# A change to a kernel

A Trainium2 kernel in raw Bass. Each change is traced through the code before it is run; then its result is given, and at the end why.

## The inputs

From the reference program:

~~~python
kernel_name = 'mk_cond_resid_d2_seqx_r4_5b225a'
~~~

The reference program's inputs, by name, type and shape:

~~~text
x: float32 [2, 1024, 256]
cond_1024: float32 [2, 256]
L0_cond_base_layer: float32 [256, 256]
L0_cond_w1: float32 [256, 256]
L0_cond_b1: float32 [256]
L0_cond_w2: float32 [256, 4096]
L0_cond_b2: float32 [4096]
L0_cond_ln_g: float32 [256]
L0_cond_ln_b: float32 [256]
L1_cond_Wx: float32 [256, 256]
L1_cond_Wh: float32 [256, 256]
L1_cond_b: float32 [256]
~~~

## The kernel

This version passes the check below.

~~~python
from contextlib import ExitStack
import numpy as np
import concourse.bass as bass
from concourse import mybir
F32, F16 = mybir.dt.float32, mybir.dt.float16
ACT, ALU = mybir.ActivationFunctionType, mybir.AluOpType
P = 128
NB = 2
T = 1024
D = 256
NM = D // P
RANK = 8
COLS = NM * NB
BLOCK = 32
HALF = BLOCK // 2
NBLOCK = T // BLOCK
PAIRS = HALF // 2
SCALE = 256.0
LN_EPS = 1e-5
A, B = 0, 1
def cond_recurrence(nc, x, cond, base, w1, b1, w2, b2, ln_g, ln_b, wx, wh, b, out):
    ctx = ExitStack()
    with ctx:
        def sb(name, shape, dt=F32):
            return ctx.enter_context(nc.sbuf_tensor(name, shape, dt))
        def pb(name, shape, dt=F32):
            return ctx.enter_context(nc.psum_tensor(name, shape, dt))
        def sem(name):
            return ctx.enter_context(nc.semaphore(name))
        ident = sb("ident", [P, P])
        ident16 = sb("ident16", [P, P], F16)
        wh_f = sb("wh_f", [P, NM, D])
        wx_f = sb("wx_f", [P, NM, D])
        base_f = sb("base_f", [P, NM, D])
        w1_f = sb("w1_f", [P, NM, D])
        w2_f = sb("w2_f", [P, NM, 2 * D * RANK])
        wh_s = sb("wh_s", [P, 2, NM, D], F16)
        wx_s = sb("wx_s", [P, 2, NM, D], F16)
        lay_f = sb("lay_f", [P, NB, NM, D])
        lay_s = sb("lay_s", [P, 2, NB, NM, D], F16)
        b_row = sb("b_row", [1, D])
        b_rest = sb("b_rest", [1, D])
        b_parts = sb("b_parts", [1, 3, D], F16)
        b_w = sb("b_w", [3, D], F16)
        ones = sb("ones", [3, PAIRS * NB], F16)
        cond_r = sb("cond_r", [NB, D])
        cond_n = sb("cond_n", [NB, D])
        cond_c = sb("cond_c", [P, COLS])
        stats = sb("stats", [NB, 6])
        mv = sb("mv", [NB, 2])
        veps = sb("veps", [NB, 1])
        rstd = sb("rstd", [NB, 2])
        warm = sb("warm", [NB, 1])
        vec_r = sb("vec_r", [3 * NM, P])
        vec_c = sb("vec_c", [P, 3, NM])
        ae = sb("ae", [P, NM, NB])
        hid = sb("hid", [P, NM, NB])
        hid_s = sb("hid_s", [P, NM, 2, NB], F16)
        w2_s = sb("w2_s", [P, 2, NM, 2 * D * RANK], F16)
        ab_sum = sb("ab_sum", [P, 4, RANK, NB])
        b2_c = sb("b2_c", [P, 4, RANK])
        ab_f = sb("ab_f", [P, 4, NB, RANK])
        ab_st = sb("ab_st", [P, 4, NB, 4, RANK], F16)
        ab_t = sb("ab_t", [NB * 4 * RANK, 4, P], F16)
        x_in = sb("x_in", [P, P])
        x_f = sb("x_f", [P, BLOCK, NM, NB])
        x_s = sb("x_s", [P, 2, BLOCK, NM, NB], F16)
        y_new = sb("y_new", [P, BLOCK, NM, NB])
        y_cur = sb("y_cur", [P, BLOCK, NM, NB])
        y_s = sb("y_s", [P, 2, BLOCK, NM, NB], F16)
        h_f = sb("h_f", [P, BLOCK, COLS])
        h_hi = sb("h_hi", [P, 2, NM, NB], F16)
        h_lo = sb("h_lo", [P, 2, NM, NB], F16)
        o_sum = sb("o_sum", [P, HALF * COLS])
        o_row = sb("o_row", [HALF * COLS, P])
        acc = [[pb(f"acc{half}{par}", [P, 512]) for par in range(2)] for half in range(2)]
        p_x = pb("p_x", [P, 512])
        p_y = pb("p_y", [P, 512])
        p_o = pb("p_o", [P, 512])
        p_ab = pb("p_ab", [P, 4 * P], F16)
        s_cond, s_vec, s_w1, s_b2, s_base = sem("s_cond"), sem("s_vec"), sem("s_w1"), sem("s_b2"), sem("s_base")
        s_w2 = [sem(f"s_w2_{n}") for n in range(4 * NM)]
        s_wh, s_wx, s_b, s_bw = sem("s_wh"), sem("s_wx"), sem("s_b"), sem("s_bw")
        s_ident = sem("s_ident")
        s_ones = sem("s_ones")
        s_hi = sem("s_hi")
        s_split = sem("s_split")
        s_bparts = sem("s_bparts")
        s_var = sem("s_var")
        s_sqrt = sem("s_sqrt")
        s_norm = sem("s_norm")
        s_turn0 = sem("s_turn0")
        s_condc = sem("s_condc")
        s_vecc = sem("s_vecc")
        s_ae = sem("s_ae")
        s_hmm = sem("s_hmm")
        s_hid = sem("s_hid")
        s_hidhi = sem("s_hidhi")
        s_w2hi = sem("s_w2hi")
        s_w2lo = sem("s_w2lo")
        s_abcol = sem("s_abcol")
        s_abst = sem("s_abst")
        s_abt = sem("s_abt")
        s_abts = sem("s_abts")
        s_lmm = sem("s_lmm")
        s_lay = sem("s_lay")
        s_layhi = sem("s_layhi")
        s_layer = sem("s_layer")
        s_link = sem("s_link")
        s_sum = [sem("s_sumA"), sem("s_sumB")]
        s_hhi = [sem("s_hhiA"), sem("s_hhiB")]
        s_hf = [sem("s_hfA"), sem("s_hfB")]
        s_hlo = [sem("s_hloA"), sem("s_hloB")]
        s_xload = sem("s_xload")
        s_xfree = sem("s_xfree")
        s_xturn = sem("s_xturn")
        s_xsplit = sem("s_xsplit")
        s_ymm = sem("s_ymm")
        s_ysplit = sem("s_ysplit")
        s_osum = sem("s_osum")
        s_oturn = sem("s_oturn")
        s_orow = sem("s_orow")
        s_store = sem("s_store")
        s_ofree = sem("s_ofree")
        s_own = sem("s_own")
        W2_PIECES = [(q, k) for q in range(4) for k in range(NM)]
        def tile_of_ab(q):
            return slice(q * P * RANK, (q + 1) * P * RANK)
        x_rows = x.rearrange("b t (m p) -> t m b p", p=P)
        out_rows = out.rearrange("b t (m p) -> t m b p", p=P)
        cols = lambda ap: ap.rearrange("p t m b -> p (t m b)")
        def take(eng, s, n):
            eng.wait_ge(s, n)
            eng.sem_clear(s)
        PARTS = [(0, 0), (1, 0), (0, 1), (1, 1)]
        LAYER = [(bb, mo, ki, pw, px) for bb in range(NB) for mo in range(NM) for ki in range(NM) for pw, px in PARTS]
        INPUT = [(par, mo, ki, pw, py) for par in range(2)
                 for mo, ki, pw, py in [(mo, None, 0, 0) for mo in range(NM)]
                 + [(mo, ki, pw, py) for mo in range(NM) for ki in range(NM) for pw, py in PARTS]]
        PAUSES = 4
        block = ctx.enter_context(nc.Block())
        @block.sync
        def _(sync):
            sync.dma_start(cond_r[:, :], cond).then_inc(s_cond, 16)
            for n, v in enumerate((ln_g, ln_b, b1)):
                sync.dma_start(vec_r[n * NM:(n + 1) * NM, :], v.rearrange("(m p) -> m p", p=P)).then_inc(s_vec, 16)
            sync.dma_start(w1_f[:, :, :], w1.rearrange("(k p) n -> p k n", p=P)).then_inc(s_w1, 16)
            for n, (q, k) in enumerate(W2_PIECES):
                sync.dma_start(w2_f[:, k, tile_of_ab(q)], w2[k * P:(k + 1) * P, tile_of_ab(q)]).then_inc(s_w2[n], 16)
            sync.dma_start(base_f[:, :, :], base.rearrange("(k p) n -> p k n", p=P)).then_inc(s_base, 16)
            sync.dma_start(x_in[:, :], x_rows[0:BLOCK]).then_inc(s_xload, 16)
            sync.dma_start(wh_f[:, :, :], wh.rearrange("(k p) n -> p k n", p=P)).then_inc(s_wh, 16)
            sync.dma_start(wx_f[:, :, :], wx.rearrange("(k p) n -> p k n", p=P)).then_inc(s_wx, 16)
            sync.wait_ge(s_xfree, 1)
            sync.dma_start(x_in[:, :], x_rows[BLOCK:2 * BLOCK]).then_inc(s_xload, 16)
            sync.sem_inc(s_ofree, 1)
            def store(q, t0, more=True):
                sync.wait_ge(s_orow, q + 1)
                sync.dma_start(out_rows[t0], o_row[:, :]).then_inc(s_store, 16)
                sync.wait_ge(s_store, (q + 1) * 16)
                if more:
                    sync.sem_inc(s_ofree, 1)
            with sync.Fori(0, NBLOCK - 2) as i:
                sync.wait_ge(s_xfree, i + 2)
                sync.dma_start(x_in[:, :], x_rows[bass.ds((i + 2) * BLOCK, BLOCK)]).then_inc(s_xload, 16)
                for half in range(2):
                    store(i * 2 + half, bass.ds(i * BLOCK + half * HALF, HALF))
            for q in range(2 * (NBLOCK - 2), 2 * NBLOCK):
                store(q, slice(q * HALF, (q + 1) * HALF), more=q < 2 * NBLOCK - 1)
        @block.gpsimd
        def _(pool):
            nc.gpsimd.memset(ident[:, :], 0.0).then_inc(s_ident, 1)
            nc.gpsimd.memset(ident16[:, :], 0.0).then_inc(s_ident, 1)
            nc.gpsimd.memset(ones[:, :], 1.0).then_inc(s_ones, 1)
            pool.wait_ge(s_ident, 2)
            for e in (ident, ident16):
                nc.gpsimd.affine_select(out=e[:, :], in_=e[:, :], compare_op=ALU.not_equal, fill=1.0,
                                        base=0, pattern=[[-1, P]], channel_multiplier=1).then_inc(s_ident, 1)
            pool.dma_start(b_row[:, :], b.rearrange("(a n) -> a n", a=1)).then_inc(s_b, 16)
            pool.dma_start(b2_c[:, :, :], b2.rearrange("(q p r) -> p q r", q=4, r=RANK)).then_inc(s_b2, 16)
            def step(n, ins):
                ins.then_inc(s_bparts, 1)
                pool.wait_ge(s_bparts, n)
            pool.wait_ge(s_b, 16)
            step(1, nc.gpsimd.tensor_scalar(b_row[:, :], b_row[:, :], SCALE, None, ALU.mult))
            step(2, nc.gpsimd.tensor_copy(b_parts[:, 0, :], b_row[:, :]))
            step(3, nc.gpsimd.tensor_sub(b_rest[:, :], b_row[:, :], b_parts[:, 0, :]))
            step(4, nc.gpsimd.tensor_copy(b_parts[:, 1, :], b_rest[:, :]))
            step(5, nc.gpsimd.tensor_sub(b_parts[:, 2, :], b_rest[:, :], b_parts[:, 1, :]))
            pool.dma_start(b_w[:, :], b_parts[0:1, :, :]).then_inc(s_bw, 16)
        @block.tensor
        def _(pe):
            def turn_x():
                take(pe, s_xload, 16)
                nc.tensor.transpose(p_x[:, 0:P], x_in[:, :], ident[:, :]).then_inc(s_xturn, 1)
            def turn_out():
                take(pe, s_osum, 1)
                nc.tensor.transpose(p_o[0:HALF * COLS, 0:P], o_sum[:, :], ident[:, :]).then_inc(s_oturn, 1)
            def layer_products(todo):
                py = p_y[:, 0:P].rearrange("p (t m b) -> p t m b", m=NM, b=NB)
                for bb, mo, ki, pw, px in todo:
                    last = nc.tensor.matmul(py[:, :, mo, bb], lay_s[:, pw, bb, ki, mo * P:(mo + 1) * P],
                                            x_s[:, px, :, ki, bb], start=(bb, mo, ki, pw, px) == LAYER[0],
                                            stop=True, skip_group_check=True)
                return last
            def input_products(half, todo):
                for par, mo, ki, pw, py in todo:
                    dst = acc[half][par][:, 0:PAIRS * COLS].rearrange("p (t m b) -> p t m b", m=NM, b=NB)[:, :, mo, :]
                    out_channels = slice(mo * P, (mo + 1) * P)
                    if ki is None:
                        nc.tensor.matmul(dst, b_w[:, out_channels], ones[:, :], start=mo == 0, stop=True,
                                         skip_group_check=True)
                    else:
                        t0 = half * HALF + par
                        nc.tensor.matmul(dst, wx_s[:, pw, ki, out_channels], y_s[:, py, t0:t0 + HALF - 1:2, ki, :],
                                         start=False, stop=True, skip_group_check=True)
            def share(todo, k):
                n = len(todo) // PAUSES
                return todo[k * n:(k + 1) * n]
            def chain_step(half, u):
                par = u % 2
                dst = acc[half][par][:, (u // 2) * COLS:(u // 2 + 1) * COLS]
                pe.wait_ge(s_hhi[half], u + 1)
                for pw in (1, 0):
                    for mo in reversed(range(NM)):
                        for ki in reversed(range(NM)):
                            nc.tensor.matmul(dst[:, mo * NB:(mo + 1) * NB], wh_s[:, pw, ki, mo * P:(mo + 1) * P],
                                             h_hi[:, par, ki, :], start=False, stop=True, skip_group_check=True)
                pe.wait_ge(s_hlo[half], u + 1)
                for mo in range(NM):
                    for ki in range(NM):
                        last = nc.tensor.matmul(dst[:, mo * NB:(mo + 1) * NB], wh_s[:, 0, ki, mo * P:(mo + 1) * P],
                                                h_lo[:, par, ki, :], start=False, stop=True, skip_group_check=True)
                last.then_inc(s_sum[half], 1)
            def half_a(first=False):
                for u in range(HALF):
                    chain_step(A, u)
                    if first and u == 0:
                        input_products(A, INPUT[len(INPUT) // 2:])
                    if not first and u == 1:
                        turn_out()
                    if 2 <= u < 2 + PAUSES:
                        input_products(B, share(INPUT, u - 2))
                pe.sem_clear(s_hhi[A])
                pe.sem_clear(s_hlo[A])
            def half_b(last=False):
                for u in range(HALF):
                    chain_step(B, u)
                    if u == 1:
                        turn_out()
                    if last:
                        continue
                    if u == 0:
                        turn_x()
                    if u == 4:
                        take(pe, s_xsplit, 1)
                    if 4 <= u < 4 + PAUSES:
                        product = layer_products(share(LAYER, u - 4))
                    if u == 3 + PAUSES:
                        product.then_inc(s_ymm, 1)
                    if u == HALF - PAUSES:
                        take(pe, s_ysplit, 1)
                    if u >= HALF - PAUSES:
                        input_products(A, share(INPUT, u - (HALF - PAUSES)))
                pe.sem_clear(s_hhi[B])
                pe.sem_clear(s_hlo[B])
            pe.wait_ge(s_ident, 4)
            pe.wait_ge(s_cond, 16)
            for k in range(NM):
                nc.tensor.transpose(p_x[:, k * NB:(k + 1) * NB], cond_r[:, k * P:(k + 1) * P], ident[0:NB, 0:NB])
            pe.wait_ge(s_vec, 48)
            nc.tensor.transpose(p_x[:, 64:64 + 3 * NM], vec_r[:, :], ident[0:3 * NM, 0:3 * NM]).then_inc(s_turn0, 1)
            pe.wait_ge(s_norm, 1)
            for k in range(NM):
                last = nc.tensor.transpose(p_y[:, k * NB:(k + 1) * NB], cond_n[:, k * P:(k + 1) * P],
                                           ident[0:NB, 0:NB])
            last.then_inc(s_turn0, 1)
            pe.wait_ge(s_ae, 1)
            pe.wait_ge(s_w1, 16)
            for mo in range(NM):
                for k in range(NM):
                    last = nc.tensor.matmul(p_o[:, mo * NB:(mo + 1) * NB], w1_f[:, k, mo * P:(mo + 1) * P],
                                            ae[:, k, :], start=k == 0, stop=k == NM - 1)
            last.then_inc(s_hmm, 1)
            pe.wait_ge(s_hid, 1)
            for n, (q, k) in enumerate(W2_PIECES):
                if n == 6:
                    turn_x()
                for pw, ready in ((0, s_w2hi), (1, s_w2lo)):
                    pe.wait_ge(ready, n + 1)
                    for r in range(RANK):
                        c = 64 + (q * RANK + r) * 2 * NB
                        w = w2_s[:, pw, k, tile_of_ab(q)].rearrange("p (d r) -> p r d", r=RANK)
                        last = nc.tensor.matmul(p_y[:, c:c + 2 * NB], w[:, r, :],
                                                hid_s[:, k].rearrange("p s b -> p (s b)"),
                                                start=n == 0 and pw == 0 and r == 0, stop=True, skip_group_check=True)
            last.then_inc(s_abcol, 1)
            pe.wait_ge(s_abst, 1)
            for q in range(4):
                last = nc.tensor.transpose(p_ab[0:NB * 4 * RANK, q * P:(q + 1) * P],
                                           ab_st[:, q].rearrange("p b s r -> p (b s r)"), ident16[:, :])
            last.then_inc(s_abt, 1)
            pe.wait_ge(s_abts, 1)
            for bb in range(NB):
                rows = slice(bb * 4 * RANK, (bb + 1) * 4 * RANK)
                for k in range(NM):
                    last = nc.tensor.matmul(acc[A][bb][:, k * D:(k + 1) * D], ab_t[rows, k, :],
                                            ab_t[rows, 2:4, :].rearrange("p k d -> p (k d)"), start=k == 0, stop=True,
                                            skip_group_check=True)
                last.then_inc(s_lmm, 1)
            take(pe, s_xsplit, 1)
            for bb in range(NB):
                pe.wait_ge(s_layer, bb + 1)
                product = layer_products([p for p in LAYER if p[0] == bb])
            product.then_inc(s_ymm, 1)
            take(pe, s_ysplit, 1)
            pe.wait_ge(s_split, 2)
            pe.wait_ge(s_bw, 16)
            pe.wait_ge(s_ones, 1)
            input_products(A, INPUT[:len(INPUT) // 2])
            half_a(first=True)
            with pe.Fori(0, NBLOCK - 1):
                half_b()
                half_a()
            half_b(last=True)
            turn_out()
        @block.scalar
        def _(act):
            def give_h(n, src, func, scale, last=False):
                half, par, slot = (n // HALF) % 2, n % 2, (n - 1) % BLOCK
                if not last:
                    nc.scalar.activation(h_hi[:, par].rearrange("p m b -> p (m b)"), src, func,
                                         scale=scale).then_inc(s_hhi[half], 1)
                nc.scalar.activation(h_f[:, slot, :], src, func, scale=scale).then_inc(s_hf[half], 1)
            def half_block(half, last=False):
                for u in range(HALF):
                    act.wait_ge(s_sum[half], u + 1)
                    give_h(half * HALF + u + 1, acc[half][u % 2][:, (u // 2) * COLS:(u // 2 + 1) * COLS],
                           ACT.Tanh, 1.0 / SCALE, last=last and u == HALF - 1)
                act.sem_clear(s_sum[half])
            act.wait_ge(s_var, 1)
            nc.scalar.activation(rstd[:, 1:2], veps[:, :], ACT.Sqrt).then_inc(s_sqrt, 1)
            nc.scalar.activation(warm[:, :], veps[:, :], ACT.Gelu)
            act.wait_ge(s_hmm, 1)
            act.wait_ge(s_vecc, 1)
            for m in range(NM):
                for dst in (hid_s[:, m, 0, :], hid[:, m, :]):
                    last = nc.scalar.activation(dst, p_o[:, m * NB:(m + 1) * NB], ACT.Gelu, bias=vec_c[:, 2, m:m + 1])
            last.then_inc(s_hidhi, 1)
            def high(dst, src, s):
                act.wait_ge(s, 16)
                nc.scalar.activation(dst[:, 0].rearrange("p k n -> p (k n)"),
                                     src[:, :, :].rearrange("p k n -> p (k n)"), ACT.Copy,
                                     scale=SCALE).then_inc(s_hi, 1)
            for n, (q, k) in enumerate(W2_PIECES):
                act.wait_ge(s_w2[n], 16)
                nc.scalar.copy(w2_s[:, 0, k, tile_of_ab(q)], w2_f[:, k, tile_of_ab(q)]).then_inc(s_w2hi, 1)
            high(wh_s, wh_f, s_wh)
            high(wx_s, wx_f, s_wx)
            for bb in range(NB):
                act.wait_ge(s_lay, bb + 1)
                nc.scalar.copy(lay_s[:, 0, bb].rearrange("p k n -> p (k n)"),
                               lay_f[:, bb].rearrange("p k n -> p (k n)")).then_inc(s_layhi, 1)
            act.wait_ge(s_condc, 1)
            give_h(0, cond_c[:, :], ACT.Copy, 1.0)
            half_block(A)
            with act.Fori(0, NBLOCK - 1):
                half_block(B)
                half_block(A)
            half_block(B, last=True)
        @block.vector
        def _(dve):
            def split_x_high():
                take(dve, s_xturn, 1)
                nc.vector.tensor_copy(cols(x_f[:, :, :, :]), p_x[:, 0:P]).then_inc(s_xfree, 1)
                nc.vector.tensor_copy(cols(x_s[:, 0]), p_x[:, 0:P]).then_inc(s_own, 1)
            def split_x_low():
                dve.wait_ge(s_own, 1)
                nc.vector.tensor_sub(cols(x_s[:, 1]), p_x[:, 0:P], cols(x_s[:, 0])).then_inc(s_xsplit, 1)
            def finish_y():
                take(dve, s_ymm, 1)
                nc.vector.scalar_tensor_tensor(cols(y_new[:, :, :, :]), cols(x_f[:, :, :, :]), 2.0, p_y[:, 0:P],
                                               ALU.mult, ALU.add).then_inc(s_own, 1)
            def split_y_high():
                dve.wait_ge(s_own, 2)
                nc.vector.tensor_copy(cols(y_s[:, 0]), cols(y_new[:, :, :, :])).then_inc(s_own, 1)
            def split_y_low():
                take(dve, s_own, 3)
                nc.vector.tensor_sub(cols(y_s[:, 1]), cols(y_new[:, :, :, :]), cols(y_s[:, 0])).then_inc(s_ysplit, 1)
            def keep_y():
                nc.vector.tensor_copy(cols(y_cur[:, :, :, :]), cols(y_new[:, :, :, :])).then_inc(s_own, 1)
                take(dve, s_own, 1)
            def sum_out(half):
                steps = slice(half * HALF, (half + 1) * HALF)
                nc.vector.tensor_add(o_sum[:, :], cols(y_cur[:, steps]),
                                     h_f[:, steps, :].rearrange("p t c -> p (t c)")).then_inc(s_osum, 1)
            def row_out():
                take(dve, s_oturn, 1)
                take(dve, s_ofree, 1)
                nc.vector.tensor_copy(o_row[:, :], p_o[0:HALF * COLS, 0:P]).then_inc(s_orow, 1)
            def chain_step(half, u):
                par, slot = u % 2, (half * HALF + u - 1) % BLOCK
                dve.wait_ge(s_hf[half], u + 1)
                nc.vector.tensor_sub(h_lo[:, par].rearrange("p m b -> p (m b)"), h_f[:, slot, :],
                                     h_hi[:, par].rearrange("p m b -> p (m b)")).then_inc(s_hlo[half], 1)
            def half_a(first=False):
                for u in range(HALF):
                    chain_step(A, u)
                    if first:
                        continue
                    if u == 0:
                        sum_out(B)
                    if u == 2:
                        keep_y()
                    if u == 3:
                        row_out()
                dve.sem_clear(s_hf[A])
            def half_b(last=False):
                for u in range(HALF):
                    chain_step(B, u)
                    if u == 0:
                        sum_out(A)
                    if u == 3:
                        row_out()
                    if last:
                        continue
                    if u == 1:
                        split_x_high()
                    if u == 2:
                        split_x_low()
                    if u == 8:
                        finish_y()
                    if u == 9:
                        split_y_high()
                    if u == 10:
                        split_y_low()
                dve.sem_clear(s_hf[B])
            count = [0]
            def linked(ins):
                count[0] += 1
                ins.then_inc(s_link, 1)
                dve.wait_ge(s_link, count[0])
            dve.wait_ge(s_cond, 16)
            linked(nc.vector.bn_stats(stats[:, :], cond_r[:, :]))
            linked(nc.vector.bn_aggr(mv[:, :], stats[:, :]))
            linked(nc.vector.tensor_scalar(veps[:, :], mv[:, 1:2], LN_EPS, None, ALU.add))
            dve.sem_inc(s_var, 1)
            dve.wait_ge(s_sqrt, 1)
            linked(nc.vector.reciprocal(rstd[:, 0:1], rstd[:, 1:2]))
            linked(nc.vector.tensor_scalar(rstd[:, 1:2], rstd[:, 0:1], rstd[:, 0:1], veps[:, 0:1], ALU.mult, ALU.mult))
            linked(nc.vector.tensor_scalar(rstd[:, 1:2], rstd[:, 1:2], -0.5, 1.5, ALU.mult, ALU.add))
            linked(nc.vector.tensor_mul(rstd[:, 0:1], rstd[:, 0:1], rstd[:, 1:2]))
            nc.vector.tensor_scalar(cond_n[:, :], cond_r[:, :], mv[:, 0:1], rstd[:, 0:1],
                                    ALU.subtract, ALU.mult).then_inc(s_norm, 1)
            dve.wait_ge(s_turn0, 1)
            nc.vector.tensor_copy(cond_c[:, :], p_x[:, 0:COLS]).then_inc(s_condc, 1)
            nc.vector.tensor_copy(vec_c[:, :, :].rearrange("p v m -> p (v m)"),
                                  p_x[:, 64:64 + 3 * NM]).then_inc(s_vecc, 1)
            dve.wait_ge(s_vecc, 1)
            dve.wait_ge(s_turn0, 2)
            for k in range(NM):
                last = nc.vector.tensor_scalar(ae[:, k, :], p_y[:, k * NB:(k + 1) * NB], vec_c[:, 0, k:k + 1],
                                               vec_c[:, 1, k:k + 1], ALU.mult, ALU.add)
            last.then_inc(s_ae, 1)
            dve.wait_ge(s_hidhi, 1)
            nc.vector.tensor_sub(hid_s[:, :, 1, :], hid[:, :, :], hid_s[:, :, 0, :]).then_inc(s_hid, 1)
            def low(dst, src, n):
                dve.wait_ge(s_hi, n + 1)
                nc.vector.scalar_tensor_tensor(
                    dst[:, 1].rearrange("p k n -> p (k n)"), src[:, :, :].rearrange("p k n -> p (k n)"), SCALE,
                    dst[:, 0].rearrange("p k n -> p (k n)"), ALU.mult, ALU.subtract).then_inc(s_split, 1)
            for n, (q, k) in enumerate(W2_PIECES):
                dve.wait_ge(s_w2hi, n + 1)
                nc.vector.tensor_sub(w2_s[:, 1, k, tile_of_ab(q)], w2_f[:, k, tile_of_ab(q)],
                                     w2_s[:, 0, k, tile_of_ab(q)]).then_inc(s_w2lo, 1)
            split_x_high()
            split_x_low()
            dve.wait_ge(s_b2, 16)
            dve.wait_ge(s_abcol, 1)
            pab = p_y[:, 64:64 + 4 * RANK * 2 * NB].rearrange("p (c s b) -> p s c b", s=2, b=NB)
            linked(nc.vector.tensor_add(ab_sum[:, :, :, :].rearrange("p q r b -> p (q r) b"), pab[:, 1],
                                        b2_c[:, :, :].rearrange("p q r -> p (q r)").unsqueeze(2)
                                        .broadcast_to([P, 4 * RANK, NB])))
            for bb in range(NB):
                last = nc.vector.tensor_add(ab_f[:, :, bb, :], ab_sum[:, :, :, bb],
                                            pab[:, 0, :, bb].rearrange("p (q r) -> p q r", r=RANK))
            linked(last)
            for ab, (hi, lo) in enumerate(((slice(0, 2), slice(2, 4)), (slice(0, 4, 2), slice(1, 4, 2)))):
                q = slice(2 * ab, 2 * ab + 2)
                st = ab_st[:, q].rearrange("p q b s r -> p (q b) s r")
                full = ab_f[:, q].rearrange("p q b r -> p (q b) r").unsqueeze(2).broadcast_to([P, 2 * NB, 2, RANK])
                linked(nc.vector.tensor_copy(st[:, :, hi, :], full))
                last = nc.vector.tensor_sub(st[:, :, lo, :], full, st[:, :, hi, :])
            last.then_inc(s_abst, 1)
            low(wh_s, wh_f, 0)
            dve.wait_ge(s_abt, 1)
            nc.vector.tensor_copy(ab_t[:, :, :].rearrange("p q d -> p (q d)"),
                                  p_ab[0:NB * 4 * RANK, :]).then_inc(s_abts, 1)
            low(wx_s, wx_f, 1)
            dve.wait_ge(s_base, 16)
            for bb in range(NB):
                dve.wait_ge(s_lmm, bb + 1)
                nc.vector.tensor_add(lay_f[:, bb].rearrange("p k n -> p (k n)"),
                                     base_f[:, :, :].rearrange("p k n -> p (k n)"), acc[A][bb][:, :]).then_inc(s_lay, 1)
            for bb in range(NB):
                dve.wait_ge(s_layhi, bb + 1)
                nc.vector.tensor_sub(lay_s[:, 1, bb].rearrange("p k n -> p (k n)"),
                                     lay_f[:, bb].rearrange("p k n -> p (k n)"),
                                     lay_s[:, 0, bb].rearrange("p k n -> p (k n)")).then_inc(s_layer, 1)
            finish_y()
            split_y_high()
            split_y_low()
            keep_y()
            half_a(first=True)
            with dve.Fori(0, NBLOCK - 1):
                half_b()
                half_a()
            half_b(last=True)
            dve.wait_ge(s_hf[A], 1)
            sum_out(B)
            row_out()
def kernel(x, cond_1024, L0_cond_base_layer, L0_cond_w1, L0_cond_b1, L0_cond_w2, L0_cond_b2, L0_cond_ln_g,
           L0_cond_ln_b, L1_cond_Wx, L1_cond_Wh, L1_cond_b):
    import concourse.bacc as bacc
    from concourse.bass_utils import run_bass_kernel_spmd
    ins = dict(x=x, cond=cond_1024, base=L0_cond_base_layer, w1=L0_cond_w1, b1=L0_cond_b1, w2=L0_cond_w2,
               b2=L0_cond_b2, ln_g=L0_cond_ln_g, ln_b=L0_cond_ln_b, wx=L1_cond_Wx, wh=L1_cond_Wh, b=L1_cond_b)
    nc = bacc.Bacc("TRN2", target_bir_lowering=False, num_devices=1)
    arrays, args = {}, {}
    for name, a in ins.items():
        a = np.ascontiguousarray(a)
        arrays[f"{name}_dram"] = a
        args[name] = nc.dram_tensor(f"{name}_dram", a.shape, mybir.dt.from_np(a.dtype), kind="ExternalInput").ap()
    args["out"] = nc.dram_tensor("out_dram", (NB, T, D), F32, kind="ExternalOutput").ap()
    cond_recurrence(nc, **args)
    r = run_bass_kernel_spmd(nc, [arrays], core_ids=[0])
    return r.results[0]["out_dram"]
~~~

## The check

Each version is built for the chip and then run in the instruction-level simulator with its race detector on. The run must end, and the outputs must be finite and agree with the reference within bounds. A version can fail by a data race, a semaphore race, a deadlock, NaN or inf, wrong values, a read of memory that it has not written, or a refusal by the build. The simulator fills memory that was never written with NaN and refuses most reads of bytes that still belong to an earlier tile.

## Change 1, to the kernel above

~~~diff
--- before.py
+++ after.py
@@ -42,7 +42,7 @@
         b_rest = sb("b_rest", [1, D])
         b_parts = sb("b_parts", [1, 3, D], F16)
         b_w = sb("b_w", [3, D], F16)
-        ones = sb("ones", [3, PAIRS * NB], F16)
+        ones = sb("ones", [3, HALF * NB], F16)
         cond_r = sb("cond_r", [NB, D])
         cond_n = sb("cond_n", [NB, D])
         cond_c = sb("cond_c", [P, COLS])
@@ -69,15 +69,15 @@
         y_cur = sb("y_cur", [P, BLOCK, NM, NB])
         y_s = sb("y_s", [P, 2, BLOCK, NM, NB], F16)
         h_f = sb("h_f", [P, BLOCK, COLS])
-        h_hi = sb("h_hi", [P, 2, NM, NB], F16)
+        h_pre = sb("h_pre", [P, 2, NM, NB], F16)
+        h_rnd = sb("h_rnd", [P, 2, NM, NB], F16)
         h_lo = sb("h_lo", [P, 2, NM, NB], F16)
         o_sum = sb("o_sum", [P, HALF * COLS])
         o_row = sb("o_row", [HALF * COLS, P])
         acc = [[pb(f"acc{half}{par}", [P, 512]) for par in range(2)] for half in range(2)]
-        p_x = pb("p_x", [P, 512])
+        pre = [pb(f"pre{half}", [P, 512]) for half in range(2)]
+        p_xo = pb("p_xo", [P, 512])
         p_y = pb("p_y", [P, 512])
-        p_o = pb("p_o", [P, 512])
-        p_ab = pb("p_ab", [P, 4 * P], F16)
         s_cond, s_vec, s_w1, s_b2, s_base = sem("s_cond"), sem("s_vec"), sem("s_w1"), sem("s_b2"), sem("s_base")
         s_w2 = [sem(f"s_w2_{n}") for n in range(4 * NM)]
         s_wh, s_wx, s_b, s_bw = sem("s_wh"), sem("s_wx"), sem("s_b"), sem("s_bw")
@@ -108,7 +108,9 @@
         s_layer = sem("s_layer")
         s_link = sem("s_link")
         s_sum = [sem("s_sumA"), sem("s_sumB")]
-        s_hhi = [sem("s_hhiA"), sem("s_hhiB")]
+        s_presum = [sem("s_presumA"), sem("s_presumB")]
+        s_hpre = [sem("s_hpreA"), sem("s_hpreB")]
+        s_hrnd = [sem("s_hrndA"), sem("s_hrndB")]
         s_hf = [sem("s_hfA"), sem("s_hfB")]
         s_hlo = [sem("s_hloA"), sem("s_hloB")]
         s_xload = sem("s_xload")
@@ -134,10 +136,12 @@
             eng.sem_clear(s)
         PARTS = [(0, 0), (1, 0), (0, 1), (1, 1)]
         LAYER = [(bb, mo, ki, pw, px) for bb in range(NB) for mo in range(NM) for ki in range(NM) for pw, px in PARTS]
-        INPUT = [(par, mo, ki, pw, py) for par in range(2)
-                 for mo, ki, pw, py in [(mo, None, 0, 0) for mo in range(NM)]
-                 + [(mo, ki, pw, py) for mo in range(NM) for ki in range(NM) for pw, py in PARTS]]
-        PAUSES = 4
+        PRODUCTS = [(mo, None, 0, 0) for mo in range(NM)] + [(mo, ki, pw, py) for mo in range(NM) for ki in range(NM)
+                                                             for pw, py in PARTS]
+        PRE = 2
+        INPUT = [(slot, *product) for slot in (0, PRE, 1) for product in PRODUCTS]
+        BEFORE = 2 * len(PRODUCTS)
+        TILES = [(mo, ki) for mo in range(NM) for ki in range(NM)]
         block = ctx.enter_context(nc.Block())
         @block.sync
         def _(sync):
@@ -192,10 +196,10 @@
         def _(pe):
             def turn_x():
                 take(pe, s_xload, 16)
-                nc.tensor.transpose(p_x[:, 0:P], x_in[:, :], ident[:, :]).then_inc(s_xturn, 1)
+                nc.tensor.transpose(p_xo[:, 0:P], x_in[:, :], ident[:, :]).then_inc(s_xturn, 1)
             def turn_out():
                 take(pe, s_osum, 1)
-                nc.tensor.transpose(p_o[0:HALF * COLS, 0:P], o_sum[:, :], ident[:, :]).then_inc(s_oturn, 1)
+                nc.tensor.transpose(p_xo[0:HALF * COLS, 0:P], o_sum[:, :], ident[:, :]).then_inc(s_oturn, 1)
             def layer_products(todo):
                 py = p_y[:, 0:P].rearrange("p (t m b) -> p t m b", m=NM, b=NB)
                 for bb, mo, ki, pw, px in todo:
@@ -204,72 +208,86 @@
                                             stop=True, skip_group_check=True)
                 return last
             def input_products(half, todo):
-                for par, mo, ki, pw, py in todo:
-                    dst = acc[half][par][:, 0:PAIRS * COLS].rearrange("p (t m b) -> p t m b", m=NM, b=NB)[:, :, mo, :]
+                for slot, mo, ki, pw, py in todo:
+                    if slot == PRE:
+                        dst, n, t = pre[half], HALF, slice(half * HALF, (half + 1) * HALF)
+                    else:
+                        dst, n, t = acc[half][slot], PAIRS, slice(half * HALF + slot, half * HALF + slot + HALF - 1, 2)
+                    dst = dst[:, 0:n * COLS].rearrange("p (t m b) -> p t m b", m=NM, b=NB)[:, :, mo, :]
                     out_channels = slice(mo * P, (mo + 1) * P)
                     if ki is None:
-                        nc.tensor.matmul(dst, b_w[:, out_channels], ones[:, :], start=mo == 0, stop=True,
+                        nc.tensor.matmul(dst, b_w[:, out_channels], ones[:, 0:n * NB], start=mo == 0, stop=True,
                                          skip_group_check=True)
                     else:
-                        t0 = half * HALF + par
-                        nc.tensor.matmul(dst, wx_s[:, pw, ki, out_channels], y_s[:, py, t0:t0 + HALF - 1:2, ki, :],
+                        nc.tensor.matmul(dst, wx_s[:, pw, ki, out_channels], y_s[:, py, t, ki, :],
                                          start=False, stop=True, skip_group_check=True)
-            def share(todo, k):
-                n = len(todo) // PAUSES
+            def share(todo, n, k):
                 return todo[k * n:(k + 1) * n]
-            def chain_step(half, u):
+            def chain_step(half, u, last=False):
                 par = u % 2
-                dst = acc[half][par][:, (u // 2) * COLS:(u // 2 + 1) * COLS]
-                pe.wait_ge(s_hhi[half], u + 1)
-                for pw in (1, 0):
-                    for mo in reversed(range(NM)):
-                        for ki in reversed(range(NM)):
-                            nc.tensor.matmul(dst[:, mo * NB:(mo + 1) * NB], wh_s[:, pw, ki, mo * P:(mo + 1) * P],
-                                             h_hi[:, par, ki, :], start=False, stop=True, skip_group_check=True)
+                full = acc[half][par][:, (u // 2) * COLS:(u // 2 + 1) * COLS].rearrange("p (m b) -> p m b", b=NB)
+                early = pre[half][:, u * COLS:(u + 1) * COLS].rearrange("p (m b) -> p m b", b=NB)
+                def onto(dst, pw, mo, ki, h):
+                    return nc.tensor.matmul(dst[:, mo, :], wh_s[:, pw, ki, mo * P:(mo + 1) * P], h[:, par, ki, :],
+                                            start=False, stop=True, skip_group_check=True)
+                pe.wait_ge(s_hpre[half], u + 1)
+                for mo, ki in TILES:
+                    onto(full, 1, mo, ki, h_pre)
+                for mo, ki in TILES[:3]:
+                    onto(full, 0, mo, ki, h_pre)
+                if not last:
+                    pe.wait_ge(s_hrnd[half], u + 1)
+                    for mo, ki in TILES:
+                        done = onto(early, 0, mo, ki, h_rnd)
+                    done.then_inc(s_presum[half], 1)
+                for mo, ki in TILES[3:]:
+                    onto(full, 0, mo, ki, h_pre)
                 pe.wait_ge(s_hlo[half], u + 1)
-                for mo in range(NM):
-                    for ki in range(NM):
-                        last = nc.tensor.matmul(dst[:, mo * NB:(mo + 1) * NB], wh_s[:, 0, ki, mo * P:(mo + 1) * P],
-                                                h_lo[:, par, ki, :], start=False, stop=True, skip_group_check=True)
-                last.then_inc(s_sum[half], 1)
-            def half_a(first=False):
+                for mo, ki in TILES:
+                    done = onto(full, 0, mo, ki, h_lo)
+                done.then_inc(s_sum[half], 1)
+            def half_a(first=False, last=False):
                 for u in range(HALF):
                     chain_step(A, u)
                     if first and u == 0:
-                        input_products(A, INPUT[len(INPUT) // 2:])
+                        input_products(A, INPUT[BEFORE:])
                     if not first and u == 1:
                         turn_out()
-                    if 2 <= u < 2 + PAUSES:
-                        input_products(B, share(INPUT, u - 2))
-                pe.sem_clear(s_hhi[A])
+                    if 2 <= u < 8:
+                        input_products(B, share(INPUT, 9, u - 2))
+                    if last:
+                        continue
+                    if u == 8:
+                        turn_x()
+                    if u == 12:
+                        take(pe, s_xsplit, 1)
+                    if u >= 12:
+                        product = layer_products(share(LAYER, 8, u - 12))
+                if not last:
+                    product.then_inc(s_ymm, 1)
+                pe.sem_clear(s_hpre[A])
+                pe.sem_clear(s_hrnd[A])
                 pe.sem_clear(s_hlo[A])
             def half_b(last=False):
                 for u in range(HALF):
-                    chain_step(B, u)
+                    chain_step(B, u, last=last and u == HALF - 1)
                     if u == 1:
                         turn_out()
                     if last:
                         continue
-                    if u == 0:
-                        turn_x()
-                    if u == 4:
-                        take(pe, s_xsplit, 1)
-                    if 4 <= u < 4 + PAUSES:
-                        product = layer_products(share(LAYER, u - 4))
-                    if u == 3 + PAUSES:
-                        product.then_inc(s_ymm, 1)
-                    if u == HALF - PAUSES:
+                    if u == 6:
                         take(pe, s_ysplit, 1)
-                    if u >= HALF - PAUSES:
-                        input_products(A, share(INPUT, u - (HALF - PAUSES)))
-                pe.sem_clear(s_hhi[B])
+                    if 6 <= u < 12:
+                        input_products(A, share(INPUT, 9, u - 6))
+                pe.sem_clear(s_hpre[B])
+                pe.sem_clear(s_hrnd[B])
                 pe.sem_clear(s_hlo[B])
             pe.wait_ge(s_ident, 4)
             pe.wait_ge(s_cond, 16)
             for k in range(NM):
-                nc.tensor.transpose(p_x[:, k * NB:(k + 1) * NB], cond_r[:, k * P:(k + 1) * P], ident[0:NB, 0:NB])
+                nc.tensor.transpose(p_xo[:, k * NB:(k + 1) * NB], cond_r[:, k * P:(k + 1) * P], ident[0:NB, 0:NB])
             pe.wait_ge(s_vec, 48)
-            nc.tensor.transpose(p_x[:, 64:64 + 3 * NM], vec_r[:, :], ident[0:3 * NM, 0:3 * NM]).then_inc(s_turn0, 1)
+            nc.tensor.transpose(p_xo[:, 64:64 + 3 * NM], vec_r[:, :], ident[0:3 * NM, 0:3 * NM]).then_inc(s_turn0, 1)
             pe.wait_ge(s_norm, 1)
             for k in range(NM):
                 last = nc.tensor.transpose(p_y[:, k * NB:(k + 1) * NB], cond_n[:, k * P:(k + 1) * P],
@@ -279,7 +297,7 @@
             pe.wait_ge(s_w1, 16)
             for mo in range(NM):
                 for k in range(NM):
-                    last = nc.tensor.matmul(p_o[:, mo * NB:(mo + 1) * NB], w1_f[:, k, mo * P:(mo + 1) * P],
+                    last = nc.tensor.matmul(p_xo[:, 256 + mo * NB:256 + (mo + 1) * NB], w1_f[:, k, mo * P:(mo + 1) * P],
                                             ae[:, k, :], start=k == 0, stop=k == NM - 1)
             last.then_inc(s_hmm, 1)
             pe.wait_ge(s_hid, 1)
@@ -297,8 +315,9 @@
             last.then_inc(s_abcol, 1)
             pe.wait_ge(s_abst, 1)
             for q in range(4):
-                last = nc.tensor.transpose(p_ab[0:NB * 4 * RANK, q * P:(q + 1) * P],
-                                           ab_st[:, q].rearrange("p b s r -> p (b s r)"), ident16[:, :])
+                last = nc.tensor.matmul(pre[A][0:NB * 4 * RANK, q * P:(q + 1) * P],
+                                        ab_st[:, q].rearrange("p b s r -> p (b s r)"), ident16[:, :],
+                                        start=q == 0, stop=True, skip_group_check=True)
             last.then_inc(s_abt, 1)
             pe.wait_ge(s_abts, 1)
             for bb in range(NB):
@@ -317,26 +336,37 @@
             pe.wait_ge(s_split, 2)
             pe.wait_ge(s_bw, 16)
             pe.wait_ge(s_ones, 1)
-            input_products(A, INPUT[:len(INPUT) // 2])
+            input_products(A, INPUT[:BEFORE])
             half_a(first=True)
-            with pe.Fori(0, NBLOCK - 1):
+            with pe.Fori(0, NBLOCK - 2):
                 half_b()
                 half_a()
+            half_b()
+            half_a(last=True)
             half_b(last=True)
             turn_out()
         @block.scalar
         def _(act):
+            def give_pre(n, src, func, scale):
+                nc.scalar.activation(h_pre[:, n % 2].rearrange("p m b -> p (m b)"), src, func,
+                                     scale=scale).then_inc(s_hpre[(n // HALF) % 2], 1)
             def give_h(n, src, func, scale, last=False):
-                half, par, slot = (n // HALF) % 2, n % 2, (n - 1) % BLOCK
+                half = (n // HALF) % 2
+                nc.scalar.activation(h_f[:, (n - 1) % BLOCK, :], src, func, scale=scale).then_inc(s_hf[half], 1)
                 if not last:
-                    nc.scalar.activation(h_hi[:, par].rearrange("p m b -> p (m b)"), src, func,
-                                         scale=scale).then_inc(s_hhi[half], 1)
-                nc.scalar.activation(h_f[:, slot, :], src, func, scale=scale).then_inc(s_hf[half], 1)
+                    nc.scalar.activation(h_rnd[:, n % 2].rearrange("p m b -> p (m b)"), src, func,
+                                         scale=scale).then_inc(s_hrnd[half], 1)
             def half_block(half, last=False):
                 for u in range(HALF):
+                    final = last and u == HALF - 1
+                    n = half * HALF + u + 1
+                    if not final:
+                        act.wait_ge(s_presum[half], u + 1)
+                        give_pre(n, pre[half][:, u * COLS:(u + 1) * COLS], ACT.Tanh, 1.0 / SCALE)
                     act.wait_ge(s_sum[half], u + 1)
-                    give_h(half * HALF + u + 1, acc[half][u % 2][:, (u // 2) * COLS:(u // 2 + 1) * COLS],
-                           ACT.Tanh, 1.0 / SCALE, last=last and u == HALF - 1)
+                    give_h(n, acc[half][u % 2][:, (u // 2) * COLS:(u // 2 + 1) * COLS], ACT.Tanh, 1.0 / SCALE,
+                           last=final)
+                act.sem_clear(s_presum[half])
                 act.sem_clear(s_sum[half])
             act.wait_ge(s_var, 1)
             nc.scalar.activation(rstd[:, 1:2], veps[:, :], ACT.Sqrt).then_inc(s_sqrt, 1)
@@ -345,7 +375,7 @@
             act.wait_ge(s_vecc, 1)
             for m in range(NM):
                 for dst in (hid_s[:, m, 0, :], hid[:, m, :]):
-                    last = nc.scalar.activation(dst, p_o[:, m * NB:(m + 1) * NB], ACT.Gelu, bias=vec_c[:, 2, m:m + 1])
+                    last = nc.scalar.activation(dst, p_xo[:, 256 + m * NB:256 + (m + 1) * NB], ACT.Gelu, bias=vec_c[:, 2, m:m + 1])
             last.then_inc(s_hidhi, 1)
             def high(dst, src, s):
                 act.wait_ge(s, 16)
@@ -362,6 +392,7 @@
                 nc.scalar.copy(lay_s[:, 0, bb].rearrange("p k n -> p (k n)"),
                                lay_f[:, bb].rearrange("p k n -> p (k n)")).then_inc(s_layhi, 1)
             act.wait_ge(s_condc, 1)
+            give_pre(0, cond_c[:, :], ACT.Copy, 1.0)
             give_h(0, cond_c[:, :], ACT.Copy, 1.0)
             half_block(A)
             with act.Fori(0, NBLOCK - 1):
@@ -372,11 +403,11 @@
         def _(dve):
             def split_x_high():
                 take(dve, s_xturn, 1)
-                nc.vector.tensor_copy(cols(x_f[:, :, :, :]), p_x[:, 0:P]).then_inc(s_xfree, 1)
-                nc.vector.tensor_copy(cols(x_s[:, 0]), p_x[:, 0:P]).then_inc(s_own, 1)
+                nc.vector.tensor_copy(cols(x_f[:, :, :, :]), p_xo[:, 0:P]).then_inc(s_xfree, 1)
+                nc.vector.tensor_copy(cols(x_s[:, 0]), p_xo[:, 0:P]).then_inc(s_own, 1)
             def split_x_low():
                 dve.wait_ge(s_own, 1)
-                nc.vector.tensor_sub(cols(x_s[:, 1]), p_x[:, 0:P], cols(x_s[:, 0])).then_inc(s_xsplit, 1)
+                nc.vector.tensor_sub(cols(x_s[:, 1]), p_xo[:, 0:P], cols(x_s[:, 0])).then_inc(s_xsplit, 1)
             def finish_y():
                 take(dve, s_ymm, 1)
                 nc.vector.scalar_tensor_tensor(cols(y_new[:, :, :, :]), cols(x_f[:, :, :, :]), 2.0, p_y[:, 0:P],
@@ -397,23 +428,28 @@
             def row_out():
                 take(dve, s_oturn, 1)
                 take(dve, s_ofree, 1)
-                nc.vector.tensor_copy(o_row[:, :], p_o[0:HALF * COLS, 0:P]).then_inc(s_orow, 1)
+                nc.vector.tensor_copy(o_row[:, :], p_xo[0:HALF * COLS, 0:P]).then_inc(s_orow, 1)
             def chain_step(half, u):
                 par, slot = u % 2, (half * HALF + u - 1) % BLOCK
                 dve.wait_ge(s_hf[half], u + 1)
                 nc.vector.tensor_sub(h_lo[:, par].rearrange("p m b -> p (m b)"), h_f[:, slot, :],
-                                     h_hi[:, par].rearrange("p m b -> p (m b)")).then_inc(s_hlo[half], 1)
-            def half_a(first=False):
+                                     h_pre[:, par].rearrange("p m b -> p (m b)")).then_inc(s_hlo[half], 1)
+            def half_a(first=False, last=False):
                 for u in range(HALF):
                     chain_step(A, u)
-                    if first:
+                    if not first:
+                        if u == 0:
+                            sum_out(B)
+                        if u == 2:
+                            keep_y()
+                        if u == 3:
+                            row_out()
+                    if last:
                         continue
-                    if u == 0:
-                        sum_out(B)
-                    if u == 2:
-                        keep_y()
-                    if u == 3:
-                        row_out()
+                    if u == 9:
+                        split_x_high()
+                    if u == 10:
+                        split_x_low()
                 dve.sem_clear(s_hf[A])
             def half_b(last=False):
                 for u in range(HALF):
@@ -425,14 +461,10 @@
                     if last:
                         continue
                     if u == 1:
-                        split_x_high()
+                        finish_y()
                     if u == 2:
-                        split_x_low()
-                    if u == 8:
-                        finish_y()
-                    if u == 9:
                         split_y_high()
-                    if u == 10:
+                    if u == 4:
                         split_y_low()
                 dve.sem_clear(s_hf[B])
             count = [0]
@@ -453,9 +485,9 @@
             nc.vector.tensor_scalar(cond_n[:, :], cond_r[:, :], mv[:, 0:1], rstd[:, 0:1],
                                     ALU.subtract, ALU.mult).then_inc(s_norm, 1)
             dve.wait_ge(s_turn0, 1)
-            nc.vector.tensor_copy(cond_c[:, :], p_x[:, 0:COLS]).then_inc(s_condc, 1)
+            nc.vector.tensor_copy(cond_c[:, :], p_xo[:, 0:COLS]).then_inc(s_condc, 1)
             nc.vector.tensor_copy(vec_c[:, :, :].rearrange("p v m -> p (v m)"),
-                                  p_x[:, 64:64 + 3 * NM]).then_inc(s_vecc, 1)
+                                  p_xo[:, 64:64 + 3 * NM]).then_inc(s_vecc, 1)
             dve.wait_ge(s_vecc, 1)
             dve.wait_ge(s_turn0, 2)
             for k in range(NM):
@@ -495,7 +527,7 @@
             low(wh_s, wh_f, 0)
             dve.wait_ge(s_abt, 1)
             nc.vector.tensor_copy(ab_t[:, :, :].rearrange("p q d -> p (q d)"),
-                                  p_ab[0:NB * 4 * RANK, :]).then_inc(s_abts, 1)
+                                  pre[A][0:NB * 4 * RANK, :]).then_inc(s_abts, 1)
             low(wx_s, wx_f, 1)
             dve.wait_ge(s_base, 16)
             for bb in range(NB):
@@ -512,9 +544,11 @@
             split_y_low()
             keep_y()
             half_a(first=True)
-            with dve.Fori(0, NBLOCK - 1):
+            with dve.Fori(0, NBLOCK - 2):
                 half_b()
                 half_a()
+            half_b()
+            half_a(last=True)
             half_b(last=True)
             dve.wait_ge(s_hf[A], 1)
             sum_out(B)
~~~

### Trace

1. The hunks, in order.
 - `ones` grows to [3, 32].
 - `h_hi` becomes `h_pre` and `h_rnd`. Banks `pre[A]`, `pre[B]` and `p_xo` come in; `p_x`, `p_o` and `p_ab` go.
 - `s_hhi` is replaced by `s_presum`, `s_hpre` and `s_hrnd`.
 - `INPUT` gains a slot `PRE`; shares stay at 9 and 8 entries.
 - PE: `turn_x`/`turn_out` both use `p_xo[:, 0:P]`. `chain_step` gets an early group. x work moves into `half_a`, and input products for A move to u=6..11 of `half_b`.
 - PE prologue: the w1 product goes to `p_xo` columns 256 and up; the ab transposes become matmuls into `pre[A]`.
 - ACT: `give_pre` is added, and `give_h` now writes `h_f` and then `h_rnd`.
 - DVE: `h_lo` subtracts `h_pre`; split_x moves to A u=9, 10 and finish_y/split_y to B u=1, 2, 4.
 - Loops shorten to NBLOCK-2 with a peeled pair.

2. PSUM space: acc 4 + pre 2 + p_xo + p_y = 8 banks of 2 KiB. That exactly fills the 8 banks per partition.

3. Do the shares cover the lists? PRODUCTS = 2 + 16 = 18, INPUT = 54 = 6·9, BEFORE = 36. LAYER = 32 = 4·8. The first half A does slots 0 and PRE before the chain and slot 1 after u=0, before u=1 uses acc[A][1]. For PRE, dst is [P,16,2], `ones[:, 0:32]` gives 32 columns, and y_s gives 16·2. All match. Each bank's first product (mo=0, ki None) has start=True. The mo=1 bias then finds clear bits and overwrites, as the Trainium skill's PSUM page describes.

4. Is the ab matmul legal and right? Stationary is ab_st[:, q], [128, 64] fp16; moving is ident16; output is 64 x 128 fp32. Four of them fill `pre[A]`'s 512 columns. start only at q=0; the others meet clear bits and overwrite. The DVE copy reads rows 0:64 after `s_abt`. The next PE write to `pre[A]` follows `take(pe, s_ysplit, 1)`, which DVE raises later than that copy. Closed.

5. Can the shared `p_xo` be overwritten or collide?
 - Prologue: cond/vec transposes are read by DVE before `s_ae`; w1 products follow `s_ae`; ACT reads them before `s_hidhi`, hence before `s_hid`, and turn_x at n=6 comes after that.
 - Steady state: turn_out at A u=1 is read by row_out at DVE u=3. turn_x runs after PE's `wait_ge(s_hlo[A], 9)`, which DVE gives after row_out. split_x reads at u=9, 10. turn_out at B u=1 follows `s_hlo[B]` >= 2, later than those reads. row_out at B u=3 precedes turn_out at the next A u=1, by `s_hlo[A]` >= 2.
 Closed.

6. Do the x loads and stores balance? turn_x: 1 in the prologue, 1 in the first half A, 30 in the loop = 32. Loads: 2 + 30 = 32. Sync at i waits `s_xfree` i+2, given in half A of block i at u=9; its previous store needed row_out at A u=3 of that block, which is earlier. The load for i=29 waits 31 and is used in block 30's half A. row_out: 32 in half B, 31 in half A, 1 final = 64 stores. No cycle.

7. Does `s_own` still count? keep_y at A u=2 goes 0→1 and clears. split_x_high at u=9 gives 1, finish_y at B u=1 gives 2, split_y_high gives 3, and `take(dve, s_own, 3)` clears at u=4. The prologue runs the same sequence. PE takes `s_ysplit` at B u=6, after DVE u=4. y_s is rewritten at B u=2, after PE's B input products at A u=2..7 (through `s_sum`, `s_hf`). y_cur is replaced only after sum_out(B) at u=0. Closed.

8. The chain, u to u+1. PE writes `early` in pre[half] after `s_hpre` >= u+1, so ACT's previous read of that bank is finished. It raises presum, and ACT reads pre while PE writes acc[half][par], another bank. ACT then reads acc[half][par] after `s_sum`; PE meanwhile works in acc[half][1-par] and may touch pre only after `s_hrnd`. At u+2, acc[par] is written after `s_hpre` u+3, issued by ACT after both acc reads. No collision.

9. Buffers of the chain. `h_pre[n % 2]` is overwritten after presum u+1. By then PE has finished step u-1, including its `s_hlo` wait, so DVE's read of that half is also done. `h_rnd` is overwritten after `s_sum` of step u, later than its PE reads in step u-1. `h_lo` is written after `s_hf`, itself after `s_sum` of the previous step. Closed.

10. Values: full = W_lo·h_pre + W_hi·h_pre + W_hi·h_lo, with h_lo = h_f - h_pre. The approximate h_pre is corrected by h_lo, which is small, so fp16 suffices. Both groups carry SCALE. Sound.

11. Semaphore clears, ordinary half. `s_hpre`, `s_hrnd` and `s_hlo` each get 16 increments and PE waits for 16 on each before clearing. `s_presum` and `s_sum` on ACT: 16 raised, 16 waited. The next increments of the same half come a half-block later.

12. Clears in `half_b(last=True)`. ACT at u=15 is `final`: no give_pre, so presum[B] has 15 raised and 15 waited. PE at u=15 skips its group by `if not last:`, so `pe.wait_ge(s_hrnd[half], u + 1)` with value 16 is never executed; the last wait is 15 at u=14. How many increments does ACT make? n=16 from half A's u=15, then n=17..31 from u=0..14, since `last=final` is false at u=14. That is 16. The sixteenth belongs to n=31.

13. Is that sixteenth increment before `pe.sem_clear(s_hrnd[B])` by another route? PE's last waits are `s_hpre[B]` >= 16 and `s_hlo[B]` >= 16. The first comes from give_pre(31), before give_h(31). The second comes from DVE after `s_hf[B]` >= 16, raised by the `h_f` activation of n=31. In `give_h`, `h_f` is issued first and `h_rnd` second, so neither wait implies that the `h_rnd` activation completed. PE then issues four h_lo products, raises `s_sum` and clears. Its only later wait is `s_osum` in turn_out, after the clear. So the increment and the clear are unordered: the semaphore may end at 0 or at 1. Everywhere else the wait for 16 covers this, including the peeled `half_b()`.

14. Does the unordered pair hurt data? `h_rnd` of n=31 is read by nobody, and no later wait uses `s_hrnd[B]`, so outputs stay right. `s_hf[A]` after its clear gets one increment and `dve.wait_ge(s_hf[A], 1)` is met. The harm is only the race itself.

15. Weighing: banks, buffers, counts and values close. The sole finding is the last `s_hrnd[B]` clear against ACT's sixteenth increment, unordered on every schedule because the wait for 16 was skipped while the producer still runs. In time the increment would probably come first, so only a detector that judges by ordering would report it; the check has one. The forecast is a semaphore race near the end of the run.

Verdict before the run: it fails with a semaphore race (chance of passing: 17 in 100).

### Result

The version failed with a semaphore race.

~~~text
SemaphoreRace: PE (I-2635) clears semaphore 150:s_hrndB from 16 to 0 but is not ordered after these increments of it, which may then land after it:
  Activation (I-3006) (incremented it to 16)
~~~

## Trying a fix

Steps 12 and 13 found this fault. The message's PE clear of `s_hrndB` is `pe.sem_clear(s_hrnd[B])` in `half_b(last=True)`; its Activation increment to 16 is the `h_rnd` activation of n=31. PE needs a wait that counts that increment before the clear.

~~~diff
--- before.py
+++ after.py
@@ -281,4 +281,5 @@
                         input_products(A, share(INPUT, 9, u - 6))
                 pe.sem_clear(s_hpre[B])
+                pe.wait_ge(s_hrnd[B], HALF)
                 pe.sem_clear(s_hrnd[B])
                 pe.sem_clear(s_hlo[B])
~~~

The wait for `HALF`, 16, orders the clear after the sixteenth increment. It cannot deadlock: ACT issues that activation after `s_sum[B]` reaches 15, with nothing further needed from PE. In ordinary halves the same wait was already met at u=15, so it adds no condition. `s_hrnd[A]` is always waited to 16, and `s_presum[B]` closes at 15 against 15. The remaining risk is a fault in the final output turn. Chance of passing: 94 in 100.

The patched version passed the check.

The run confirms that the clear of `s_hrnd[B]` is now ordered and that no further fault shows, and the patched version was not run on a chip. The patch cures the fault. In the earlier halves the wait was already met. At the end PE also waits for an activation that nobody reads, before the last `turn_out()`. Not issuing that n=31 activation would be another place to mend.

## Why change 1 failed

The deciding rule, which the message states, is that a clear must be ordered after every increment it is meant to absorb. A wait on the semaphore of an activation issued earlier, as `s_hpre[B]` and `s_hf[B]` are here, does not supply that order. Before the change, PE's `chain_step` waited for `s_hhi[half]` at every u, the last one included, so each clear came after all 16 increments.

On a chip, a late increment would leave the semaphore at 1. By the code, nothing later in this kernel waits on it or reads that `h_rnd`, so only the checker objects for this run (not run).

The trace in hindsight. The forecast was right, and by the reported cause. Steps 12 and 13, which hold, decided it. The result bears out step 15's statement that the check's detector judges by ordering: it reported the clear even though the value had already reached its full count. Recounts agree: 1 + 1 + 30 = 32 calls of `turn_x`, 32 + 31 + 1 = 64 of `row_out`, 54 = 6·9 and 32 = 4·8. The pass of the patched version supports the closures of banks, buffers and counts in the simulator only. Step 10's claim that `h_lo` "is small" was not quantified.

To carry over. When a final iteration skips a semaphore wait, count the producer's increments against the last wait still executed before the clear. Check too whether any other wait proves that the producer's last increment, not merely its neighbour in the queue, has completed.
